# A change to a kernel

A Trainium2 kernel in raw Bass. Each change is traced through the code before it is run; then its result is given, and at the end why.

## The inputs

From the reference program:

~~~python
kernel_name = 'mk_seq_preln_d1_jaxref_r4_11a00e'
~~~

The reference program's inputs, by name, type and shape:

~~~text
L0_attn_x: float32 [2, 2048, 1024]
L0_attn_Wq_d: float32 [1024, 12]
L0_attn_bq_d: float32 [12]
L0_attn_W_qk: float32 [12, 128]
L0_attn_b_qk: float32 [128]
L0_attn_Wkv_d: float32 [1024, 4]
L0_attn_bkv_d: float32 [4]
L0_attn_Wv_u: float32 [4, 1024]
L0_attn_bv_u: float32 [1024]
L0_attn_Wo: float32 [1024, 1024]
L0_attn_bo: float32 [1024]
L0_ffn_lora_A: float32 [8, 16, 1024]
L0_ffn_lora_B: float32 [8, 1024, 16]
L0_ffn_W: float32 [1024, 1024]
L0_ffn_bias: float32 [1024]
L0_ffn_lora_weights: float32 [8]
~~~

## The kernel

This version passes the check below. Parts that the changes do not touch are left out, as marked.

~~~python
from contextlib import ExitStack
import concourse.bass as bass
from concourse import mybir
F32 = mybir.dt.float32
F32R = mybir.dt.float32r
BF16 = mybir.dt.bfloat16
I32 = mybir.dt.int32
ALU = mybir.AluOpType
ACT = mybir.ActivationFunctionType
AX = mybir.AxisListType
P = 128
N = 512
def build_block(nc, x, wq_d, bq_d, w_qk, b_qk, wkv_d, bkv_d, wv_u, bv_u, wo, bo,
                lora_a, lora_b, w_ffn, bias_ffn, lora_w, out):
    B, S, D = x.shape
    QL = wq_d.shape[1]
    L = wkv_d.shape[1]
    H = w_qk.shape[1] // L
# ... lines 19 to 22 left out
    SCALE = L ** -0.5
    BOUND_LIMIT = 30.0
    T = B * S
    CHUNKS = T // N
    CB = S // N
    TT = N // P
    KT = S // P
# ... lines 30 to 42 stand in the diff
        def sem(name):
            return ctx.enter_context(nc.semaphore(name))
        ps = ctx.enter_context(nc.psum_tensor("ps", [P, 8, N], F32))
# ... lines 46 to 51 stand in the diff
        down_bias = sb("down_bias", [P, 1], F32)
        wqk_sb = sb("wqk_sb", [P, P], F32)
# ... lines 54 to 66 stand in the diff
        AREA = 2 * KB * D
        area_at = nc.sbuf_base
        area = sb("area", [P, AREA], F32)
        w_eff = nc.alloc_sbuf_tensor_at("w_eff", [P, 2, KB, D], F32R, offset=area_at)
        q_f32 = area[:, 0:T]
# ... lines 72 to 87 stand in the diff
        recip = sb("recip", [P, TT, 4, 4], F32)
        y = sb("y", [P, TT, D], F32)
        xn = sb("xn", [P, TT, D], F32)
# ... lines 91 to 98 stand in the diff
        small = sb("small", [P, 512], F32)
        shift_min = sb("shift_min", [P, B + 1], F32)
        tight_f = sb("tight_f", [1, 1], F32)
        tight = sb("tight", [1, 1], I32)
        row_max = sb("row_max", [P, TT, H], F32)
# ... lines 104 to 108 left out
        wkv_in = small[:, 0:KB * L].rearrange("p (k n) -> p k n", k=KB)
        wq_in = small[:, 32:32 + KB * QL].rearrange("p (k n) -> p k n", k=KB)
        coef = small[:, 136:137]
        wvbv_t = small[:, 144:144 + G4 * L + G4]
        wv_t = wvbv_t[:, 0:G4 * L].rearrange("p (g n) -> p g n", g=G4)
        bv_col = wvbv_t[:, G4 * L:G4 * L + G4]
        bias_row = small[0:1, 192:192 + P]
        bkv_row = small[0:1, 320:320 + L]
        bq_row = small[0:1, 330:330 + QL]
        bv_rows = small[0:G4, 384:384 + P]
        w_in = sem("w_in")
        lora_in = sem("lora_in")
# ... lines 121 to 128 stand in the diff
        prep_ps = sem("prep_ps")
# ... lines 130 to 138 left out
        lat_ready = sem("lat_ready")
        q_ps = sem("q_ps")
        caug_ps = sem("caug_ps")
        caug_ready = sem("caug_ready")
# ... lines 143 to 149 stand in the diff
        bound_w_ps = sem("bound_w_ps")
# ... lines 151 to 154 left out
        shift_stored = sem("shift_stored")
# ... lines 156 to 159 left out
        m_loaded = sem("m_loaded")
# ... lines 161 to 167 left out
        m_stored = sem("m_stored")
        m_reloaded = sem("m_reloaded")
        q_loaded = [sem("q_loaded0"), sem("q_loaded1")]
        s_ready = sem("s_ready")
        exp_done = sem("exp_done")
        pv_done = sem("pv_done")
# ... lines 174 to 186 left out
        block = ctx.enter_context(nc.Block())
# ... lines 188 to 198 stand in the diff
        SUMS, SHARED = 6, 7
        TILE_STEPS = 2 + 3 * KB
        TURN_AT = 18 + 2 * TILE_STEPS
        TILE_AT = [18, 18 + TILE_STEPS, TURN_AT + 2, TURN_AT + 2 + TILE_STEPS]
        STORE_AT = [min(-(-(at + TILE_STEPS) // KT), G4 - 1) for at in TILE_AT]
        LOAD_AT = [min(g + 1, G4 - 1) for g in STORE_AT]
        PREP_LORA, PREP_VO, PREP_PART, PREP_BIAS, PREP_W = 2, 4, 6, 8, 10
        PREP_ALL = PREP_W + 4 * KB
        @block.sync
        def _(sp):
            for s in START_AT_2:
                sp.sem_inc(s, START)
            for slot in range(2):
                sp.sem_inc(q_stored[slot], Q_STORES)
            def first_tiles(half):
                for t in range(TT):
                    sp.dma_start(x_tiles[half][:, t, :], x_t[half * TT + t]).then_inc(x_in[half][t], 16)
# ... lines 216 to 221 stand in the diff
            sp.dma_start(bqk_sb[:, 0:1], b_qk.rearrange("(p a) -> p a", a=1)).then_inc(w_in, 16)
            first_tiles(1)
            sp.dma_start(bv_rows, bv_u.rearrange("(g p) -> g p", p=P)).then_inc(lora_in, 16)
            sp.dma_start(coef, lora_w.rearrange("(n a b) -> n a b", a=1, b=1).to_broadcast([NL, RANK, 1])
                         ).then_inc(lora_in, 16)
            sp.dma_start(attn_bias[:, :], bo.rearrange("(a n) -> a n", a=1).to_broadcast([P, D])).then_inc(lora_in, 16)
            sp.dma_start(ffn_bias[:, :], bias_ffn.rearrange("(a n) -> a n", a=1).to_broadcast([P, D])).then_inc(lora_in, 16)
# ... lines 229 to 232 left out
                    sp.dma_start(x_tiles[half][:, t, :], x_t[(c + 2) * TT + t]).then_inc(x_in[half][t], 16)
# ... lines 234 to 240 stand in the diff
                for half in range(2):
                    load_tiles(i * 2 + half, half)
                    store_q(i * 2 + half - 2, half)
            def store_shifts(b):
                sp.wait_ge(shift_split, b + 1)
# ... lines 246 to 263 stand in the diff
            store_shifts(1)
            for slot in range(2):
                sp.wait_ge(q_stored[slot], Q_STORES * (1 + CHUNKS // 2))
            sp.wait_ge(shift_stored, SHIFTS)
            sp.wait_ge(tight_ok, 1)
            with sp.If(sp.value_load(tight[:, :], min_val=0, max_val=1) < 1):
                with sp.Fori(0, CHUNKS) as c:
                    with sp.Fori(0, G4) as g:
                        load_q(c, g, 1, m_loaded)
                        sp.wait_ge(m_read, 1)
# ... lines 274 to 283 stand in the diff
            for a in range(KB):
# ... lines 285 to 303 left out
            def beside_attention(c, first, last):
                for g in range(G4):
                    if not (first and g == 0):
                        sp.wait_ge(s_ready, PAIRS * (c * G4 + g))
# ... lines 308 to 317 left out
                    for t in range(TT):
                        if g == LOAD_AT[t]:
                            load_x(c, t, first)
# ... lines 321 to 326 left out
            for t in range(TT):
# ... lines 328 to 333 stand in the diff
                               pattern=[[-1, P]], channel_multiplier=1).then_inc(const_ok, 1)
# ... lines 335 to 357 stand in the diff
                    pool.wait_ge(x_back[t], (c + 1) * 16)
                    pool.tensor_tensor(y[:, t, :], y[:, t, :], attn_bias[:, :], ALU.add).then_inc(xb_ready, 1)
                for t in range(TT):
                    pool.wait_ge(xn_ready, (CHUNKS + c) * TT + t + 1)
                    pool.tensor_tensor(y[:, t, :], y[:, t, :], ffn_bias[:, :], ALU.add).then_inc(yb_ready, 1)
        @block.scalar
        def _(act):
            act.sem_inc(down_done, KB)
# ... lines 366 to 374 left out
            def move_latents(c, slot):
                act.wait_ge(lat_split, START + c - 1)
# ... lines 377 to 379 left out
            def move_products(c, slot, rounds):
# ... lines 381 to 384 left out
                act.wait_ge(q_stored[slot], Q_STORES * (rounds + 1))
# ... lines 386 to 396 left out
            def move_chunk(c, slot, rounds, first=False, last=False):
                for kb in range(KB):
# ... lines 399 to 401 left out
                    if kb in (0, 2, 4, 5) and not last:
                        if kb == 0 and not first:
                            act.wait_ge(t_ready, START + c * KB)
                        normalise(c + 1, 1 - slot, (0, 2, 4, 5).index(kb))
                    if kb == 4 and not first:
                        move_latents(c - 1, 1 - slot)
                    if kb == KB - 1 and not first:
                        move_products(c - 1, 1 - slot, rounds)
# ... lines 410 to 416 stand in the diff
                    move_chunk(i * 2 + half + 1, 1 - half, i)
            move_chunk(CHUNKS - 1, 1, CHUNKS // 2 - 1, last=True)
# ... lines 419 to 422 left out
            with act.If(act.value_load(tight[:, :], min_val=0, max_val=1) < 1):
                with act.Fori(0, CHUNKS) as c:
                    nc.scalar.activation(lat[:, 0, :], q_f32[:, bass.ds(c * N, N)], ACT.Abs).then_inc(m_abs, 1)
# ... lines 426 to 445 stand in the diff
        @block.tensor
        def _(pe):
# ... lines 448 to 450 left out
            nc.tensor.matmul(ps[:, 7, 0:1], bias_row, ones[0:1, 0:1], start=True, stop=True).then_inc(bias_ps, 1)
            pe.wait_ge(down_ok, 3)
            def turn_x(c, slot, kb):
                if kb >= 4:
                    pe.wait_ge(t_moved, START + c * KB + kb - 3)
                for t in range(TT):
                    last = nc.tensor.transpose(ps[:, kb % 4, bass.ts(t, P)], xn_tiles[slot][:, t, bass.ts(kb, P)], ident[:, :])
                last.then_inc(t_ready, 1)
# ... lines 459 to 465 left out
            def sum_parts(c):
                pe.wait_ge(part_ready, START + c + 1)
                pe.wait_ge(lat_ready, START + c)
                nc.tensor.matmul(ps[:, 5, :], spread[:, :], down_part[:, :], start=True, stop=True).then_inc(spread_ps, 1)
            def use_latents(c, slot):
                pe.wait_ge(lat_ready, START + c + 1)
                pe.wait_ge(caug_ready, START + c)
                for t in range(TT):
# ... lines 474 to 480 stand in the diff
                nc.tensor.matmul(ps[:, 5, 0:1], sel_latent[:, :], c_maxb[:, b:b + 1], start=True, stop=True
                                 ).then_inc(bound_w_ps, 1)
            def bounds(b):
                pe.wait_ge(bound_w_ready, b + 1)
                for j in range(CB):
                    last = nc.tensor.matmul(ps[32 * j:32 * j + H, b, :], bound_w[:, b, :], q_abs[:, b * CB + j, :],
                                            start=True, stop=True)
                last.then_inc(bound_ps, 1)
            def stage1(c, slot, first=False, beside=None):
# ... lines 490 to 518 left out
            nc.tensor.matmul(ps[0:1, 7, 0:P], shift_min[:, B:B + 1], ident[:, :], start=True, stop=True).then_inc(tight_ps, 1)
            pe.wait_ge(tight_ok, 1)
            with pe.If(pe.value_load(tight[:, :], min_val=0, max_val=1) < 1):
# ... lines 522 to 536 stand in the diff
                            pe.drain().then_inc(m_read, 1)
                        pe.wait_ge(m_abs, 1)
                        pe.sem_inc(m_abs, -1)
                        nc.tensor.matmul(ps[0:H, 6, :], bound_w[:, b, :], lat[:, 0, :], start=True, stop=False).then_inc(m_used, 1)
                        for t in range(TT):
                            last = nc.tensor.matmul(ps[0:H, 6, bass.ts(t, P)], row_max[:, t, :], ident[:, :],
# ... lines 543 to 549 stand in the diff
                pe.wait_ge(lora_in, LORA_IN)
                for g in range(G4):
                    nc.tensor.transpose(ps[:, SHARED, bass.ts(g, L)], wv_in[:, bass.ts(g, P)], ident[0:L, 0:L])
                nc.tensor.transpose(ps[:, SHARED, G4 * L:G4 * L + G4], bv_rows, ident[0:G4, 0:G4]).then_inc(prep_ps, 1)
            def turn_lora(m):
                free_bank(m)
                for a in range(4):
                    last = nc.tensor.transpose(ps[:, SHARED, bass.ts(a, P)],
                                               lora_b_sb[:, (m - PREP_LORA) * 4 + a].rearrange("p n r -> p (n r)"), ident[:, :])
                last.then_inc(prep_ps, 1)
            def times_wo(m, weights, odd):
# ... lines 561 to 564 left out
                for g in range(odd, G4, 2):
                    i = g // 2
                    last = nc.tensor.matmul(ps[32 * i:32 * i + 32, SHARED, :], weights[:, g, :],
                                            w_stage[half][:, g // 2, bass.ts(g % 2, N)], start=(odd == 0), stop=(odd == 1))
                if odd == 1:
                    last.then_inc(prep_ps, 1)
# ... lines 571 to 574 left out
            def turn_w(k):
# ... lines 576 to 580 left out
                for a in range(4):
                    last = nc.tensor.transpose(ps[:, SHARED, bass.ts(a, P)], w_stage[half][:, a, bass.ts(kb, P)], ident[:, :])
                last.then_inc(prep_ps, 1)
            def lora_update(k):
                free_bank(PREP_W + 2 * k + 1)
                nc.tensor.matmul(ps[:, SHARED, :], lora_a_sb[:, bass.ts(k % KB, P)],
                                 lora_bt[:, bass.ts(k // KB, N)], start=True, stop=True).then_inc(prep_ps, 1)
            def prepare(g, kt):
                if g == 0 and kt == 7:
                    turn_values()
                if g == 0 and kt in (9, 12):
                    turn_lora(PREP_LORA + kt // 12)
                if g == 1 and kt % 2 == 0:
                    times_wo(PREP_VO + kt // 4, lv if kt < 8 else bv_wide, kt // 2 % 2)
                if g == 2 and kt in (4, 8):
                    sum_bias(PREP_BIAS + kt // 8)
                k, step = divmod((g - 3) * KT + kt, 5)
                if g >= 3 and step == 0:
# ... lines 599 to 620 stand in the diff
                pe.wait_ge(o_moved, 2 * c + half + 1)
                for t in range(TT):
                    last = nc.tensor.transpose(ps[:, SHARED, bass.ts(t, P)], o_sb[:, bass.ts(t, P)], ident[:, :])
                last.then_inc(o_turned, 1)
            THREE = ((0, 0), (0, 1), (1, 0))
            def turn_back(p):
                pe.wait_ge(o_normed, (p + 1) * 2)
                for t in range(TT):
                    last = nc.tensor.transpose(ps[:, SHARED, bass.ts(t, P)], o_q[:, t, :], ident[:, :])
                last.then_inc(o_back, 1)
            def project(p, t, n, bank):
                for i, (a, b) in enumerate(THREE):
                    last = nc.tensor.matmul(ps[:, bank, :], o_t[:, a, bass.ts(t, P)], w_vo[:, b, bass.ts(n, N)],
                                            start=(i == 0), stop=(i == 2))
                last.then_inc(proj_ready, 1)
            def turn_xn(p, t, u, bank):
                pe.wait_ge(xn_ready, (CHUNKS + p) * TT + t + 1)
                for a in range(4):
                    last = nc.tensor.transpose(ps[:, bank, bass.ts(a, P)], xn[:, t, bass.ts(4 * u + a, P)], ident[:, :])
                last.then_inc(t_ready, 1)
            def dense(p, t, half, kb, bank):
                for i, (a, b) in enumerate(THREE):
                    last = nc.tensor.matmul(ps[:, bank, :], xn_t[:, t % 2, a, kb, :], w_eff[:, b, kb, bass.ts(half, N)],
                                            start=(kb + i == 0), stop=(kb == KB - 1 and i == 2))
                if kb == KB - 1:
# ... lines 646 to 656 stand in the diff
                    project(p, t, n, SHARED)
                for t in range(TT):
                    step = g * KT + kt - TILE_AT[t]
                    if step == 0:
                        if t == 2:
                            pe.wait_ge(o_normed, 2 * c + 1)
                        elif t:
# ... lines 664 to 668 left out
                    elif 3 <= step < TILE_STEPS and step % 3 < 2:
                        half, kb = divmod((step - 3) // 3 * 2 + step % 3, KB)
                        if kb == 0 and half == 0:
                            pe.wait_ge(t_moved, START + CHUNKS * KB + (p * TT + t + 1) * 2)
                        elif kb == 0:
                            pe.wait_ge(ffn_moved, START + (p * TT + t) * 2 + 1)
                        dense(p, t, half, kb, SHARED)
# ... lines 676 to 694 stand in the diff
                            pe.wait_ge(prep_ok, PREP_W + 8)
                            turn_o(c, 0)
                        if not first and g * KT + kt == TURN_AT:
                            pe.wait_ge(ffn_moved, START + ((c - 1) * TT + 2) * 2)
                            turn_o(c, 0)
                        if first:
                            prepare(g, kt)
                        else:
                            dense_beside(c, g, kt)
# ... lines 704 to 706 left out
                attention(c, 0, 0)
# ... lines 708 to 714 stand in the diff
            pe.wait_ge(exp_done, CHUNKS * G4 * PAIRS)
# ... lines 716 to 742 left out
        def _(dve):
            class Chain:
                def __init__(self, s):
                    self.sem, self.n = s, 0
                def put(self, ins):
                    self.n += 1
                    ins.then_inc(self.sem, 1)
                def wait(self):
                    dve.wait_ge(self.sem, self.n)
                def then(self, ins):
                    self.put(ins)
                    self.wait()
                def end(self):
                    self.wait()
                    dve.sem_inc(self.sem, -self.n)
# ... lines 758 to 760 left out
            def deviations(ch, slot=0, tiles=range(TT)):
# ... lines 762 to 770 left out
                for _ in range(3):
                    ch.then(nc.vector.scalar_tensor_tensor(out=a, in0=r, scalar=-0.5, in1=r, op0=ALU.mult, op1=ALU.mult))
                    ch.then(nc.vector.tensor_tensor(a, a, v, ALU.mult))
                    ch.then(nc.vector.scalar_tensor_tensor(out=r, in0=a, scalar=1.5, in1=r, op0=ALU.add, op1=ALU.mult))
                ch.end()
            def normalise(tiles=range(TT)):
                for t in tiles:
                    nc.vector.tensor_scalar(xn[:, t, :], y[:, t, :], mv[:, t, 0:1], nw[:, 0, 3, t:t + 1],
# ... lines 779 to 785 stand in the diff
                    ch.then(nc.vector.tensor_reduce(smallest, shift, AX.X, ALU.min))
# ... lines 787 to 796 stand in the diff
                ch.end()
                nc.vector.tensor_tensor(low, bank_part, high.bitcast(F32), ALU.subtract).then_inc(moved, 1)
            def statistics(rounds, half):
# ... lines 800 to 804 left out
                nc.vector.scalar_tensor_tensor(out=nw[:, half, 2, :], in0=mv[:, :, 0], scalar=-1.0, in1=nw[:, half, 3, :],
                                               op0=ALU.mult, op1=ALU.mult).then_inc(norm_ready, 1)
            def split_latents(c, slot, meanwhile=None):
# ... lines 808 to 826 stand in the diff
                dve.wait_ge(bound_w_ps, b + 1)
                nc.vector.tensor_scalar(bound_w[:, b, :], head_of_row[:, :], ps[:, 5, 0:1], None, ALU.mult
                                        ).then_inc(bound_w_ready, 1)
            def judge():
                nc.vector.tensor_reduce(shift_min[:, B:B + 1], shift_min[:, 0:B], AX.X, ALU.min).then_inc(min_ready, 1)
                dve.wait_ge(tight_ps, 1)
                ch = Chain(v_set)
                ch.then(nc.vector.tensor_reduce(tight_f[:, :], ps[0:1, 7, 0:P], AX.X, ALU.min))
                ch.end()
                nc.vector.tensor_scalar(tight[:, :], tight_f[:, :], -BOUND_LIMIT, None, ALU.is_ge).then_inc(tight_ok, 1)
                dve.wait_ge(first_shift, PARTS * 16)
                dve.wait_ge(shift_stored, SHIFTS_0)
            dve.wait_ge(const_ok, 4)
            ch = Chain(v_set)
            ch.put(nc.vector.memset(bias_row, 0.0))
# ... lines 842 to 861 stand in the diff
            ch.end()
            dve.sem_inc(down_ok, 1)
            dve.wait_ge(bias_ps, 1)
# ... lines 865 to 871 stand in the diff
# ... lines 872 to 875 left out
            dve.wait_ge(lat_split, START + CB)
# ... lines 877 to 891 left out
            with dve.If(dve.value_load(tight[:, :], min_val=0, max_val=1) < 1):
                dve.wait_ge(shift_stored, SHIFTS)
                with dve.Fori(0, CHUNKS) as c:
                    with dve.Fori(0, G4) as g:
                        for u in range(4 * TT):
                            dve.wait_ge(m_scores, u + 1)
                            nc.vector.tensor_reduce(row_max[:, u % TT, bass.ds(g * 4 + u // TT, 1)],
                                                    ps[:, 4 * (u % 2):4 * (u % 2) + KT // 4, :], AX.XY, ALU.max
                                                    ).then_inc(m_max, 1)
                        dve.sem_inc(m_scores, -4 * TT)
# ... lines 902 to 907 stand in the diff
            ch.put(nc.vector.memset(lv[:, :, :], 0.0))
            ch.put(nc.vector.memset(bv_wide[:, :, :], 0.0))
            ch.wait()
            ch.end()
            dve.wait_ge(prep_ok, 1)
            for g in range(G4):
                for h in range(4):
                    at = 16 * (g % 2) + L * h
                    nc.vector.tensor_copy(lv[32 * h:32 * h + 32, g, at:at + L], wv_t[32 * h:32 * h + 32, g, :])
            nc.vector.tensor_copy(bv_wide[:, :, 0:1], bv_col.unsqueeze(2)).then_inc(prep_ok, 1)
            for half in range(2):
                m = PREP_LORA + half
                dve.wait_ge(prep_ps, m)
                nc.vector.tensor_scalar(lora_bt[:, bass.ts(half, N)], ps[:, SHARED, :], coef, LORA_SCALE,
                                        ALU.mult, ALU.mult).then_inc(prep_ok, 1)
# ... lines 923 to 926 left out
            for half in range(2):
                m = PREP_PART + half
                dve.wait_ge(prep_ps, m)
                nc.vector.tensor_copy(part_f[:, m % 2, :], ps[:, SHARED, :]).then_inc(prep_ok, 1)
            for half in range(2):
                m = PREP_BIAS + half
                dve.wait_ge(prep_ps, m)
                nc.vector.tensor_tensor(attn_bias[:, bass.ts(half, N)], ps[:, SHARED, :], attn_bias[:, bass.ts(half, N)],
                                        ALU.add).then_inc(prep_ok, 1)
            def move_w(k):
                m, kb, cols = PREP_W + 2 * k, k % KB, bass.ts(k // KB, N)
# ... lines 938 to 946 left out
            def move_o(c, half, first=False):
                dve.wait_ge(pv_done, (c * 2 + half + 1) * 4 * KT)
# ... lines 949 to 951 left out
            def norm_o(c, half):
# ... lines 953 to 956 left out
                nc.vector.reciprocal(recip[:, :, :, :], turned[:, :, :, :, L]).then_inc(v_rec, 1)
                dve.wait_ge(v_rec, c * 2 + half + 1)
                for t in range(TT):
                    last = nc.vector.tensor_tensor(
                        o_q[:, t, 64 * half:64 * half + 64].rearrange("p (g h d) -> p h g d", h=4, d=L),
                        turned[:, t, :, :, 0:L], recip[:, t, :, :].unsqueeze(3).to_broadcast([P, 4, 4, L]), ALU.mult)
                last.then_inc(o_normed, 1)
# ... lines 964 to 1049 left out
~~~

## The check

Each version is built for the chip and then run in the instruction-level simulator with its race detector on. The run must end, and the outputs must be finite and agree with the reference within bounds. A version can fail by a data race, a semaphore race, a deadlock, NaN or inf, wrong values, a read of memory that it has not written, or a refusal by the build. The simulator fills memory that was never written with NaN and refuses most reads of bytes that still belong to an earlier tile.

## Change 1, to the kernel above

~~~diff
--- before.py
+++ after.py
@@ -30,13 +30,16 @@
     KB = D // P
     G4 = H // 4
     W5 = L + 1
-    PARTS = 3
+    PROBS = 3
+    PARTS = 2
     ROWS = PARTS * W5
-    QROW = 96
+    TILE = 32
+    KEYS = PARTS * ROWS
+    QROW = 3 * TILE + KEYS
     assert H * L == P and NL * RANK == P and D == 2 * N and HD == 32
     x_t = x.rearrange("b s d -> (b s) d").rearrange("(t p) d -> t p d", p=P)
     out_t = out.rearrange("b s d -> (b s) d").rearrange("(t p) d -> t p d", p=P)
-    qd = nc.dram_tensor("q_parts", [H, ROWS, T], BF16, kind="Internal").ap()
+    qd = nc.dram_tensor("q_parts", [H, ROWS, T], F32, kind="Internal").ap()
     with ExitStack() as ctx:
         def sb(name, shape, dt):
             return ctx.enter_context(nc.sbuf_tensor(name, shape, dt))
@@ -46,6 +49,7 @@
         ident = sb("ident", [P, P], F32)
         ones = sb("ones", [P, P], F32)
         head_of_row = sb("head_of_row", [P, H], F32)
+        less_high = sb("less_high", [P, 1], F32)
         w_down = sb("w_down", [P, KB, 32], F32)
         fold = sb("fold", [P, 32], F32)
         spread = sb("spread", [P, P], F32)
@@ -54,13 +58,17 @@
         bqk_sb = sb("bqk_sb", [P, 2], F32)
         sel_latent = sb("sel_latent", [P, P], F32)
         lora_a_sb = sb("lora_a_sb", [P, D], F32)
+        lora_bt_at = nc.sbuf_base
         lora_bt = sb("lora_bt", [P, D], F32)
+        shift_f = nc.alloc_sbuf_tensor_at("shift_f", [P, 2, N], F32, offset=lora_bt_at)
         lv = sb("lv", [P, G4, 32], F32)
         bv_wide = sb("bv_wide", [P, G4, 32], F32)
         attn_bias = sb("attn_bias", [P, D], F32)
         ffn_bias = sb("ffn_bias", [P, D], F32)
         w_vo = sb("w_vo", [P, 2, D], F32R)
+        o_t_at = nc.sbuf_base
         o_t = sb("o_t", [P, 2, N], F32R)
+        shift_parts = nc.alloc_sbuf_tensor_at("shift_parts", [P, PARTS, N], F32R, offset=o_t_at)
         xn_t_at = nc.sbuf_base
         xn_t = sb("xn_t", [P, 2, 2, KB, P], F32R)
         q_abs = nc.alloc_sbuf_tensor_at("q_abs", [P, CHUNKS, N], F32, offset=xn_t_at)
@@ -72,16 +80,16 @@
         xn_b = area[:, T:T + TT * D].rearrange("p (t d) -> p t d", t=TT)
         xt_b = area[:, T + TT * D:T + 2 * TT * D].rearrange("p (t d) -> p t d", t=TT)
         x_turned = area[:, T + 2 * TT * D:T + 2 * TT * D + KB * N].rearrange("p (k n) -> p k n", k=KB)
-        key_t = sb("key_t", [P, T], BF16)
+        key_t = sb("key_t", [P, T], F32R)
         CW = 3 * W5
         c_wide = sb("c_wide", [P, T // P, CW + 32], F32)
-        q_in = sb("q_in", [P, 2, 4, N], BF16)
+        q_in = sb("q_in", [P, 2, N], F32R)
         probs_at = nc.sbuf_base
-        probs = sb("probs", [P, 2, 4 * N], F32)
+        probs = sb("probs", [P, PROBS, 4 * N], F32)
         lat = nc.alloc_sbuf_tensor_at("lat", [P, 2, N], F32, offset=probs_at)
         down_part = nc.alloc_sbuf_tensor_at("down_part", [P, N], F32, offset=probs_at + 4 * 2 * N)
-        part_b = nc.alloc_sbuf_tensor_at("part_b", [P, 2, N], BF16, offset=probs_at + 4 * 3 * N)
-        q_parts = nc.alloc_sbuf_tensor_at("q_parts_sb", [P, 2, PARTS, N], BF16, offset=probs_at + 4 * 4 * N)
+        part_b = nc.alloc_sbuf_tensor_at("part_b", [P, N], F32R, offset=probs_at + 4 * 3 * N)
+        q_parts = nc.alloc_sbuf_tensor_at("q_parts_sb", [P, 2, PARTS, N], F32R, offset=probs_at + 4 * 4 * N)
         part_f = sb("part_f", [P, 2, N], F32)
         o_sb = sb("o_sb", [P, N], F32)
         o_q = sb("o_q", [P, TT, H * L], F32)
@@ -91,8 +99,6 @@
         stats = sb("stats", [P, TT, 2, 6], F32)
         mv = sb("mv", [P, TT, 2], F32)
         nw = sb("nw", [P, 2, 4, TT], F32)
-        shift_f = sb("shift_f", [P, 2, N], F32)
-        shift_parts = sb("shift_parts", [P, PARTS, N], BF16)
         c_max = sb("c_max", [P, CHUNKS], F32)
         c_maxb = sb("c_maxb", [P, B], F32)
         bound_w = sb("bound_w", [P, B, H], F32)
@@ -121,8 +127,8 @@
         stage_in = [sem("stage_in0"), sem("stage_in1")]
         const_ok = sem("const_ok")
         zero_ok = sem("zero_ok")
+        wqk_zero = sem("wqk_zero")
         pool_zero = sem("pool_zero")
-        q_zero = sem("q_zero")
         bias_ps = sem("bias_ps")
         down_ok = sem("down_ok")
         v_set, v_ln, v_lat, v_shift, v_rec, v_hi = (sem(n) for n in ("v_set", "v_ln", "v_lat", "v_shift", "v_rec", "v_hi"))
@@ -143,7 +149,6 @@
         lat_split = sem("lat_split")
         q_read = sem("q_read")
         q_here = [sem("q_here0"), sem("q_here1")]
-        p_own = sem("p_own")
         q_split = sem("q_split")
         q_stored = [sem("q_stored0"), sem("q_stored1")]
         abs_ready = sem("abs_ready")
@@ -188,11 +193,14 @@
         W_IN = 6 * 16
         LORA_IN = (6 + KB) * 16
         PAIRS = 2 * KT
+        STEPS = G4 * KT
+        BEHIND = 2
         UNITS = 2 * TT
         START = 2
         START_AT_2 = (t_moved, lat_ready, caug_ready, q_read, lat_split, caug_ps, q_ps, part_ready, spread_ps,
                       t_ready, ffn_moved, y_ready, proj_ready, o_back, ffn_ready)
         Q_STORES = 16 * PARTS
+        Q_LOADS = 16 * 4
         SHIFTS = 16 * PARTS * (CHUNKS - 1)
         SHIFTS_0 = 16 * PARTS * (CB - 1)
         SCORE_SLOTS = 3
@@ -216,6 +224,7 @@
             first_tiles(0)
             sp.dma_start(wkv_in, wkv_d.rearrange("(k p) n -> p k n", p=P)).then_inc(w_in, 16)
             sp.dma_start(wq_in, wq_d.rearrange("(k p) n -> p k n", p=P)).then_inc(w_in, 16)
+            sp.wait_ge(wqk_zero, 1)
             sp.dma_start(wqk_sb[QROW:QROW + QL, :], w_qk).then_inc(w_in, 16)
             sp.dma_start(bq_row, bq_d.rearrange("(a n) -> a n", a=1)).then_inc(w_in, 16)
             sp.dma_start(bkv_row, bkv_d.rearrange("(a n) -> a n", a=1)).then_inc(w_in, 16)
@@ -234,7 +243,7 @@
             def store_q(c, slot):
                 sp.wait_ge(q_split, c + 1)
                 for k in range(PARTS):
-                    sp.dma_start(qd[:, k * W5:k * W5 + L, bass.ds(c * N, N)], q_parts[:, slot, k, :]).then_inc(q_stored[slot], 16)
+                    sp.dma_start(qd[:, k * W5:k * W5 + L, bass.ds(c * N, N)], q_parts[:, slot, k, :].bitcast(F32)).then_inc(q_stored[slot], 16)
             for half in range(2):
                 load_tiles(half, half)
             with sp.Fori(1, CHUNKS // 2 - 1) as i:
@@ -246,18 +255,17 @@
                 for j in range(CB):
                     for k in range(PARTS):
                         sp.dma_start(qd[:, k * W5 + L, (b * CB + j) * N:(b * CB + j + 1) * N],
-                                     shift_parts[32 * j:32 * j + H, k, :]
+                                     shift_parts[32 * j:32 * j + H, k, :].bitcast(F32)
                                      ).then_inc(first_shift if b + j == 0 else shift_stored, 16)
             def load_q(c, g, slot, done):
-                src = qd[bass.ds(g * 4, 4), :, bass.ds(c * N, N)].rearrange("h r n -> r h n")
-                for j in range(PARTS):
-                    sp.dma_start(q_in[32 * j:32 * j + ROWS, slot], src).then_inc(done, 16)
+                for h in range(4):
+                    src = qd[bass.ds(g * 4 + h, 1), :, bass.ds(c * N, N)].to_broadcast([PARTS, ROWS, N])
+                    sp.dma_start(q_in[TILE * h:TILE * h + KEYS, slot, :].bitcast(F32), src).then_inc(done, 16)
             for c in (CHUNKS - 4, CHUNKS - 3):
                 store_q(c, c % 2)
             store_shifts(0)
             sp.wait_ge(q_stored[0], Q_STORES * (CHUNKS // 2))
             sp.wait_ge(first_shift, PARTS * 16)
-            sp.wait_ge(q_zero, 1)
             load_q(0, 0, 0, q_loaded[0])
             for c in (CHUNKS - 2, CHUNKS - 1):
                 store_q(c, c % 2)
@@ -274,10 +282,10 @@
                         sp.sem_inc(m_read, -1)
                     sp.wait_ge(m_split, c + 1)
                     for k in range(PARTS):
-                        sp.dma_start(qd[:, k * W5 + L, bass.ds(c * N, N)], shift_parts[0:H, k, :]).then_inc(m_stored, 16)
+                        sp.dma_start(qd[:, k * W5 + L, bass.ds(c * N, N)], shift_parts[0:H, k, :].bitcast(F32)).then_inc(m_stored, 16)
                     sp.wait_ge(m_stored, PARTS * 16)
                     sp.sem_inc(m_stored, -PARTS * 16)
-                sp.wait_ge(q_loaded[0], PARTS * 16)
+                sp.wait_ge(q_loaded[0], Q_LOADS)
                 load_q(0, 0, 0, m_reloaded)
             sp.wait_ge(t_ready, START + CHUNKS * KB)
             sp.dma_start(wv_in, wv_u).then_inc(lora_in, 16)
@@ -328,6 +336,7 @@
                 sp.wait_ge(out_done[t], CHUNKS * 16)
         @block.gpsimd
         def _(pool):
+            pool.memset(wqk_sb[:, :], 0.0).then_inc(wqk_zero, 1)
             pool.memset(ident[:, :], 0.0).then_inc(pool_zero, 1)
             pool.wait_ge(pool_zero, 1)
             pool.affine_select(out=ident[:, :], in_=ident[:, :], compare_op=ALU.not_equal, fill=1.0, base=0,
@@ -335,23 +344,14 @@
             pool.memset(ones[:, :], 1.0).then_inc(const_ok, 1)
             pool.memset(w_down[:, :, :], 0.0).then_inc(const_ok, 1)
             pool.memset(spread[:, :], 0.0).then_inc(const_ok, 1)
-            pool.memset(key_t[:, :], 0.0).then_inc(zero_ok, 1)
             pool.memset(c_wide[:, :, :], 0.0).then_inc(zero_ok, 1)
-            pool.memset(q_in[:, :, :, :], 0.0).then_inc(q_zero, 1)
             with pool.Fori(0, CHUNKS // 2) as i:
                 for slot in range(2):
                     cols = bass.ds((i * 2 + slot) * N, N)
-                    rest, parts = part_f[:, 1, :], q_parts[:, slot]
+                    parts = q_parts[:, slot].bitcast(F32)
                     pool.wait_ge(q_here[slot], 2)
-                    pool.tensor_tensor(rest, q_f32[:, cols], parts[:, 0, :], ALU.subtract).then_inc(p_own, 1)
-                    pool.wait_ge(p_own, 1)
-                    pool.tensor_copy(parts[:, 1, :], rest).then_inc(p_own, 1)
-                    pool.wait_ge(p_own, 2)
-                    pool.tensor_tensor(parts[:, 2, :], rest, parts[:, 1, :], ALU.subtract).then_inc(p_own, 1)
-                    pool.wait_ge(p_own, 3)
                     pool.sem_inc(q_here[slot], -2)
-                    pool.sem_inc(p_own, -3)
-                    pool.sem_inc(q_split, 1)
+                    pool.tensor_tensor(parts[:, 1, :], q_f32[:, cols], parts[:, 0, :], ALU.subtract).then_inc(q_split, 1)
             pool.wait_ge(prep_ok, PREP_W)
             with pool.Fori(0, CHUNKS) as c:
                 for t in range(TT):
@@ -410,7 +410,7 @@
             for t in range(TT):
                 normalise(0, 0, t)
             act.wait_ge(down_ok, 3)
-            act.wait_ge(zero_ok, 2)
+            act.wait_ge(zero_ok, 1)
             move_chunk(0, 0, 0, first=True)
             with act.Fori(0, CHUNKS // 2 - 1) as i:
                 for half in range(2):
@@ -426,20 +426,21 @@
                     act.wait_ge(m_used, 1)
                     act.sem_inc(m_used, -1)
             def exps(c, first):
-                for g in range(G4):
-                    for kt in range(KT):
-                        for pair in range(2):
-                            i = 2 * kt + pair
-                            act.wait_ge(s_ready, (c * G4 + g) * PAIRS + i + 1)
-                            if first and g == 0 and i == 2:
-                                for slot in range(2):
-                                    act.wait_ge(q_stored[slot], Q_STORES * (1 + CHUNKS // 2))
-                            if pair == 0 and not (first and g == 0 and kt < 2):
-                                act.wait_ge(pv_done, (c * G4 + g) * KT + kt - 1)
-                            nc.scalar.activation(probs[:, kt % 2, bass.ts(pair, 2 * N)],
-                                                 ps[:, 2 * (i % SCORE_SLOTS):2 * (i % SCORE_SLOTS) + 2, :]
-                                                 .rearrange("p a n -> p (a n)"),
-                                                 ACT.Exp).then_inc(exp_done, 1)
+                for step in range(STEPS):
+                    for pair in range(2):
+                        i = 2 * step + pair
+                        act.wait_ge(s_ready, c * 2 * STEPS + i + 1)
+                        if pair == 0 and first and step == 1:
+                            for slot in range(2):
+                                act.wait_ge(q_stored[slot], Q_STORES * (1 + CHUNKS // 2))
+                        if pair == 0 and step >= PROBS:
+                            act.wait_ge(pv_done, c * STEPS + step - PROBS + 1)
+                        elif pair == 0 and step < STEPS % PROBS and not first:
+                            act.wait_ge(pv_done, c * STEPS + step - STEPS % PROBS + 1)
+                        nc.scalar.activation(probs[:, step % PROBS, bass.ts(pair, 2 * N)],
+                                             ps[:, 2 * (i % SCORE_SLOTS):2 * (i % SCORE_SLOTS) + 2, :]
+                                             .rearrange("p a n -> p (a n)"),
+                                             ACT.Exp).then_inc(exp_done, 1)
             exps(0, True)
             with act.Fori(1, CHUNKS) as c:
                 exps(c, False)
@@ -474,7 +475,7 @@
                     last = nc.tensor.transpose(ps[:, 6, bass.ts(t, P)], lat[:, slot, bass.ts(t, P)], ident[:, :])
                 last.then_inc(caug_ps, 1)
                 pe.wait_ge(q_read, START + c)
-                nc.tensor.matmul(ps[:, 7, :], wqk_sb[QROW:QROW + QL, :], lat[QROW:QROW + QL, slot, :], start=True, stop=True
+                nc.tensor.matmul(ps[:, 7, :], wqk_sb[96:P, :], lat[96:P, slot, :], start=True, stop=True
                                  ).then_inc(q_ps, 1)
             def largest(b):
                 pe.wait_ge(c_max_ready, b + 1)
@@ -522,15 +523,16 @@
                 for b in range(B):
                     with pe.Fori(b * CB, (b + 1) * CB) as c:
                         with pe.Fori(0, G4):
-                            pe.wait_ge(m_loaded, PARTS * 16)
-                            pe.sem_inc(m_loaded, -PARTS * 16)
+                            pe.wait_ge(m_loaded, Q_LOADS)
+                            pe.sem_inc(m_loaded, -Q_LOADS)
                             for u in range(4 * TT):
                                 if u >= 2:
                                     pe.wait_ge(m_max, u - 1)
                                 for n in range(KT // 4):
                                     last = nc.tensor.matmul(ps[:, 4 * (u % 2) + n, :],
-                                                            q_in[:, 1, u // TT, bass.ts(u % TT, P)],
-                                                            key_t[:, b * S + n * N:b * S + (n + 1) * N], start=True, stop=True)
+                                                            q_in[TILE * (u // TT):TILE * (u // TT) + KEYS, 1, bass.ts(u % TT, P)],
+                                                            key_t[TILE * (u // TT):TILE * (u // TT) + KEYS,
+                                                                  b * S + n * N:b * S + (n + 1) * N], start=True, stop=True)
                                 last.then_inc(m_scores, 1)
                             pe.wait_ge(m_max, 4 * TT)
                             pe.sem_inc(m_max, -4 * TT)
@@ -543,7 +545,7 @@
                                                     start=False, stop=(t == TT - 1))
                         last.then_inc(m_sum_ps, 1)
                         pe.wait_ge(m_split, c + 1)
-                pe.wait_ge(m_reloaded, PARTS * 16)
+                pe.wait_ge(m_reloaded, Q_LOADS)
             def free_bank(m):
                 pe.wait_ge(prep_ok, m)
             def turn_values():
@@ -599,22 +601,25 @@
                     turn_w(k)
                 if g >= 3 and step == 2:
                     lora_update(k)
-            def scores(c, b, g, kt, pair, first):
-                i, at = 2 * kt + pair, 2 * ((2 * kt + pair) % SCORE_SLOTS)
-                if i >= SCORE_SLOTS:
-                    pe.wait_ge(exp_done, (c * G4 + g) * PAIRS + i - SCORE_SLOTS + 1)
-                elif i < 2 and not (first and g == 0):
-                    pe.wait_ge(exp_done, (c * G4 + g) * PAIRS - 1 + i)
-                for h in (0, 1):
-                    last = nc.tensor.matmul(ps[:, at + h, :], key_t[:, bass.ts(b * KT + kt, P)], q_in[:, g % 2, 2 * pair + h, :],
-                                            start=True, stop=True)
-                last.then_inc(s_ready, 1)
-            def values(c, b, g, kt):
+            def scores(c, b, step, first):
+                g, kt = divmod(step, KT)
+                if step:
+                    pe.wait_ge(exp_done, 2 * (c * STEPS + step) - 1)
+                elif not first:
+                    pe.wait_ge(exp_done, 2 * c * STEPS)
+                for h in range(4):
+                    at = 2 * ((2 * step + h // 2) % SCORE_SLOTS) + h % 2
+                    last = nc.tensor.matmul(ps[:, at, :], key_t[TILE * h:TILE * h + KEYS, bass.ts(b * KT + kt, P)],
+                                            q_in[TILE * h:TILE * h + KEYS, g % 2, :], start=True, stop=True)
+                    if h % 2:
+                        last.then_inc(s_ready, 1)
+            def values(c, b, step):
+                g, kt = divmod(step, KT)
                 at = CW - W5 * (g % 4)
-                pe.wait_ge(exp_done, (c * G4 + g) * PAIRS + 2 * kt + 2)
+                pe.wait_ge(exp_done, 2 * (c * STEPS + step) + 2)
                 for h in range(4):
                     last = nc.tensor.matmul(ps[32 * h:32 * h + 32, SUMS, :], c_wide[:, b * KT + kt, at:at + 32],
-                                            probs[:, kt % 2, bass.ts(h, N)], start=(kt == 0 and g % 4 == 0),
+                                            probs[:, step % PROBS, bass.ts(h, N)], start=(kt == 0 and g % 4 == 0),
                                             stop=(kt == KT - 1 and g % 4 == 3))
                 last.then_inc(pv_done, 1)
             def turn_o(c, half):
@@ -646,11 +651,11 @@
                     last.then_inc(ffn_ready, 1)
             def dense_beside(c, g, kt):
                 p = c - 1
-                if g == 0 and kt == 4:
+                if g == 0 and kt == BEHIND + 3:
                     turn_back(p)
-                if g == 0 and 6 <= kt < 6 + 2 * TT:
-                    t, n = divmod(kt - 6, 2)
-                    if kt == 6:
+                if g == 0 and BEHIND + 5 <= kt < BEHIND + 5 + 2 * TT:
+                    t, n = divmod(kt - BEHIND - 5, 2)
+                    if t == 0 and n == 0:
                         pe.wait_ge(o_t_ready, p + 1)
                     else:
                         pe.wait_ge(y_ready, START + (p * TT + t) * 2 + n)
@@ -676,19 +681,17 @@
             def attention(c, b, b_before=None):
                 first = b_before is None
                 for g in range(G4):
-                    pe.wait_ge(q_loaded[g % 2], (c * (G4 // 2) + g // 2 + 1) * 16 * PARTS)
+                    pe.wait_ge(q_loaded[g % 2], (c * (G4 // 2) + g // 2 + 1) * Q_LOADS)
                     for kt in range(KT):
-                        for pair in range(2):
-                            scores(c, b, g, kt, pair, first)
-                        if kt == 0 and g:
-                            values(c, b, g - 1, KT - 1)
-                        elif kt == 0 and not first:
-                            values(c - 1, b_before, G4 - 1, KT - 1)
-                        elif kt:
-                            if kt == 1 and g % 4 == 0 and not (first and g == 0):
+                        step = g * KT + kt
+                        scores(c, b, step, first)
+                        if step >= BEHIND:
+                            if (step - BEHIND) % (4 * KT) == 0 and not (first and g == 0):
                                 pe.wait_ge(o_moved, 2 * c + g // 4)
-                            values(c, b, g, kt - 1)
-                        if kt == 2 and g == 0 and not first:
+                            values(c, b, step - BEHIND)
+                        elif not first:
+                            values(c - 1, b_before, STEPS + step - BEHIND)
+                        if kt == BEHIND + 1 and g == 0 and not first:
                             pe.wait_ge(ffn_moved, START + (c - 1) * TT * 2)
                             turn_o(c - 1, 1)
                         if first and kt == 3 and g == 4:
@@ -708,7 +711,8 @@
             attention(CB, 1, 0)
             with pe.Fori(CB + 1, CHUNKS) as c:
                 attention(c, 1, 1)
-            values(CHUNKS - 1, B - 1, G4 - 1, KT - 1)
+            for step in range(STEPS - BEHIND, STEPS):
+                values(CHUNKS - 1, B - 1, step)
             p = CHUNKS - 1
             turn_o(p, 1)
             turn_back(p)
@@ -779,7 +783,7 @@
                                             ALU.subtract, ALU.mult).then_inc(xn_ready, 1)
             def split_shift(rows, bank, done, smallest=None, then=None):
                 ch = Chain(v_shift)
-                shift, shift_r = shift_f[0:rows, 0, :], shift_f[0:rows, 1, :]
+                shift = shift_f[0:rows, 0, :]
                 parts = shift_parts[0:rows]
                 ch.then(nc.vector.tensor_scalar(shift, ps[0:rows, bank, :], -1.0, None, ALU.mult))
                 if smallest is not None:
@@ -787,10 +791,8 @@
                 if then:
                     then()
                 ch.then(nc.vector.tensor_copy(parts[:, 0, :], shift))
-                ch.then(nc.vector.tensor_tensor(shift_r, shift, parts[:, 0, :], ALU.subtract))
-                ch.then(nc.vector.tensor_copy(parts[:, 1, :], shift_r))
                 ch.end()
-                nc.vector.tensor_tensor(parts[:, 2, :], shift_r, parts[:, 1, :], ALU.subtract).then_inc(done, 1)
+                nc.vector.tensor_tensor(parts[:, 1, :], shift, parts[:, 0, :].bitcast(F32), ALU.subtract).then_inc(done, 1)
             def split_three_pass(high, low, bank_part, moved):
                 ch = Chain(v_hi)
                 ch.then(nc.vector.tensor_copy(high, bank_part))
@@ -808,19 +810,16 @@
                 ch = Chain(v_lat)
                 cols = bass.ds(c * N, N)
                 src = lat[:, slot, :]
+                dve.wait_ge(lat_split, START + c)
                 dve.wait_ge(lat_ready, START + c + 1)
-                ch.put(nc.vector.tensor_copy(part_b[0:96, 0, :], src[0:96, :]))
+                ch.put(nc.vector.tensor_copy(part_b[:, :], src))
                 ch.put(nc.vector.tensor_reduce(c_max[:, bass.ds(c, 1)], src, AX.X, ALU.max, apply_absolute_value=True))
-                ch.put(nc.vector.tensor_copy(key_t[0:32, cols], src[0:32, :]))
                 ch.wait()
+                ch.end()
                 if meanwhile:
                     meanwhile()
-                ch.then(nc.vector.tensor_tensor(part_f[0:96, 0, :], src[0:96, :], part_b[0:96, 0, :], ALU.subtract))
-                ch.put(nc.vector.tensor_copy(key_t[32:64, cols], part_f[32:64, 0, :]))
-                ch.then(nc.vector.tensor_copy(part_b[64:96, 1, :], part_f[64:96, 0, :]))
-                ch.end()
-                nc.vector.tensor_tensor(key_t[64:96, cols], part_f[64:96, 0, :], part_b[64:96, 1, :], ALU.subtract
-                                        ).then_inc(lat_split, 1)
+                nc.vector.scalar_tensor_tensor(out=key_t[:, cols], in0=part_b[:, :].bitcast(F32), scalar=less_high[:, 0:1], in1=src,
+                                               op0=ALU.mult, op1=ALU.add).then_inc(lat_split, 1)
             def largest(b):
                 nc.vector.tensor_reduce(c_maxb[:, b:b + 1], c_max[:, bass.ts(b, CB)], AX.X, ALU.max).then_inc(c_max_ready, 1)
             def weigh(b):
@@ -842,20 +841,23 @@
             ch.put(nc.vector.tensor_copy(sel_latent[:, :].rearrange("p (h d) -> p h d", d=L),
                                          ident[:, 0:L].unsqueeze(1).to_broadcast([P, H, L])))
             ch.put(nc.vector.tensor_reduce(head_of_row[:, :], ident[:, :].rearrange("p (h d) -> p h d", d=L), AX.X, ALU.add))
+            ch.put(nc.vector.tensor_reduce(less_high[:, :], ident[:, :].rearrange("p (h r) -> p h r", r=TILE)[:, :, ROWS:KEYS],
+                                           AX.XY, ALU.add))
             ch.put(nc.vector.tensor_reduce(fold[:, :], ident[:, :].rearrange("p (i m) -> p m i", m=32), AX.X, ALU.add))
             ch.wait()
-            for j in range(PARTS):
-                ch.put(nc.vector.tensor_copy(spread[:, 32 * j:32 * j + 16], fold[:, 0:16]))
+            for h in range(4):
+                ch.put(nc.vector.tensor_copy(spread[:, TILE * h:TILE * h + KEYS].rearrange("p (i d) -> p i d", d=W5)[:, :, 0:L],
+                                             fold[:, 0:L].unsqueeze(1).to_broadcast([P, KEYS // W5, L])))
             ch.put(nc.vector.tensor_copy(spread[:, QROW:QROW + QL], fold[:, 16:16 + QL]))
             statistics(1, 0)
             dve.wait_ge(w_in, W_IN)
             ch.put(nc.vector.tensor_scalar(bqk_sb[:, 1:2], bqk_sb[:, 0:1], SCALE, None, ALU.mult))
-            for i in range(PARTS):
-                ch.put(nc.vector.tensor_copy(w_down[:, :, W5 * i:W5 * i + L], wkv_in))
-                for j in range(PARTS):
-                    col = 32 * j + W5 * i
-                    ch.put(nc.vector.tensor_copy(bias_row[:, col:col + L], bkv_row))
-                ch.put(nc.vector.memset(bias_row[:, W5 * i + L:W5 * i + W5], 1.0))
+            ch.put(nc.vector.tensor_scalar(less_high[:, :], less_high[:, :], -1.0, None, ALU.mult))
+            ch.put(nc.vector.tensor_copy(w_down[:, :, 0:L], wkv_in))
+            for h in range(4):
+                for i in range(KEYS // W5):
+                    ch.put(nc.vector.tensor_copy(bias_row[:, TILE * h + W5 * i:TILE * h + W5 * i + L], bkv_row))
+                ch.put(nc.vector.memset(bias_row[:, TILE * h:TILE * h + ROWS].rearrange("p (i d) -> p i d", d=W5)[:, :, L:W5], 1.0))
             ch.put(nc.vector.tensor_copy(w_down[:, :, 16:16 + QL], wq_in))
             ch.put(nc.vector.tensor_copy(bias_row[:, QROW:QROW + QL], bq_row))
             ch.wait()
@@ -865,7 +867,6 @@
             nc.vector.tensor_copy(down_bias[:, :], ps[:, 7, 0:1]).then_inc(down_ok, 1)
             dve.sem_inc(down_ok, 1)
             statistics(1, 1)
-            dve.wait_ge(zero_ok, 2)
             dve.wait_ge(xn_ready, TT)
             statistics(2, 0)
             with dve.Fori(0, CHUNKS // 2 - 2) as i:
@@ -902,6 +903,7 @@
                     dve.wait_ge(m_sum_ps, 1)
                     dve.sem_inc(m_sum_ps, -1)
                     split_shift(H, 6, m_split)
+            dve.wait_ge(shift_stored, SHIFTS)
             dve.wait_ge(prep_ps, 1)
             nc.vector.tensor_copy(wvbv_t, ps[:, SHARED, 0:G4 * L + G4]).then_inc(prep_ok, 1)
             ch = Chain(v_set)
~~~

### Trace

1. Hunks in order.
- Constants: `PROBS = 3`, `PARTS = 2`, `TILE = 32`, `KEYS`, `QROW = 3 * TILE + KEYS`; `qd` becomes F32.
- New `less_high`; `shift_f` aliases `lora_bt`; `shift_parts` (F32R) aliases `o_t`.
- `key_t`, `q_in`, `part_b`, `q_parts` become F32R; `probs` gets 3 slots.
- Semaphores: `wqk_zero` added; `q_zero`, `p_own` removed; `STEPS`, `BEHIND`, `Q_LOADS = 64`.
- SP: wait on `wqk_zero`; bitcast stores; `load_q` issues four broadcast DMAs.
- Pool: memset of `wqk_sb`; memsets of `key_t`, `q_in` removed; split in one subtraction.
- ACT: `zero_ok` 1; `exps` runs over `step`, slots and banks counted per chunk.
- PE: q matmul on partitions 96..127; row-tiled scores; `values` two steps behind; `turn_o` and `dense_beside` one step later.
- DVE: two-part splits, new `spread`, `bias_row`, `less_high`; `zero_ok` wait removed; unconditional `shift_stored` wait.

2. Sizes. `wkv_in` spans `KB * L` columns before column 32, and `D == 2 * N` gives KB = 8, so L ≤ 4; `at = 16 * (g % 2) + L * h` with four heads gives L = 4, H = 32, G4 = 8, W5 = 5. ROWS = 10, KEYS = 20, QROW = 116. `bounds` writes `32 * j` for j < CB, and the fallback uses `KT // 4` of four banks: CB = 4, KT = 16 fits. `CHUNKS - 4 == CB` style use of `store_shifts(0)` fits B = 2, CHUNKS = 8. STEPS = 128, PAIRS = 32, STEPS % 3 = 2. QL ≤ 12 must hold for 116 + QL ≤ 128, though `bq_row` and `w_down[..., 16:16 + QL]` allow up to 16.

3. Is `wqk_sb[96:P]` written? The Pool memset zeroes all of it, the DMA into rows 116.. waits `wqk_zero`. `lat[96:P]` comes from `spread`, all 128 partitions; rows 96..115 hold latents, multiplied by zero weights. Finite, and the product is unchanged. Start partition 96 is a legal tile row.

4. Key layout. Per tile, key rows 0..9 carry high parts (F32R rounding on write of `src + 0 * high`), rows 10..19 carry `src - high` through `less_high = -1`. `q_in` rows are [qh, sh, ql, sl] twice. The bias ones sit only at rows 4 and 9; rows 14 and 19 have zero `spread` columns and zero bias. The sum is (qh+ql)(kh+kl) + sh + sl. `values` reads `c_wide` built from transposed `lat`, whose columns 0..4 keep latent plus one; that copy is in left-out lines. `less_high` is reduced before `ch.wait()` and negated after it. All 128 rows of `key_t` are written by the `scalar_tensor_tensor`, so the removed memset is not needed; `q_in` is read only on the 20 loaded rows per tile.

5. Score banks inside a chunk. Step s writes slots (2s)%3 and (2s+1)%3, one bank per head, so four row tiles go to four different banks. The earlier users are i = 2s−3 and 2s−2. The wait `exp_done ≥ 2(c·128+s) − 1` covers local exps 0..2s−2. Step 1: slots 2, 0; wait base+1 covers exp 0 on slot 0; slot 2's last user is in the previous chunk, covered by step 0's wait `2 * c * STEPS`, all exps of that chunk. Step 127: slots 254%3 = 2, 255%3 = 0; wait base+253 covers exp 252. ACT reads slot i%3, which matches `at`.

6. `probs` slots. Step s ≥ 3 waits `pv_done ≥ base + s − 2`, values of step s−3, same slot. Across chunks: steps 125, 126, 127 use slots 2, 0, 1. Step 0 waits base − 1, values 126 (slot 0). Step 1 waits base, values 127 (slot 1). Step 2 uses slot 2, last read by values 125, covered by step 0's wait earlier in ACT's stream. Cycle test: PE issues scores(c,0), values(c−1,126), scores(c,1) waits exp_done base2+1, which needs exp(c,0,0), which needs values 126, already issued. exp step 1 needs values 127, issued after scores(c,1). No cycle.

7. Aliases of `probs`, first chunk. Slot 0 is bytes 0..8192: `lat` 0..4096, `down_part` 4096..6144, `part_b` 6144..8192. `q_parts` is 2·2·512·4 = 8192 bytes from 8192, exactly slot 1; the `q_stored` wait stands before step 1, pair 0. Slot 2 has no alias. `part_b` is last read by the instruction that raises `lat_split`, a wait chain PE needs for `key_t` anyway.

8. `part_b` reuse. The new `dve.wait_ge(lat_split, START + c)` waits for chunk c−1's final instruction: `lat_split` is 2 plus chunks done, so 2 + c is met after chunk c−1. For c = 0 it needs SP's initial increment. Closed.

9. Pool split. `sem_inc(q_here, -2)` now precedes the subtraction. Can the next producer increment early? ACT rewrites `q_parts[slot]` only after `q_stored[slot]`, which follows `q_split`, which follows the subtraction, issued after the decrement. The second contributor to `q_here` is in left-out lines. The first part is written by ACT lines left out, now into an F32R tile.

10. Removed `dve.wait_ge(zero_ok, 2)`. It guarded `key_t`'s memset, now gone, and `c_wide`'s. ACT keeps `zero_ok ≥ 1` before `move_products`, which appears to own `c_wide`; that write is not printed.

11. `shift_f` over `lora_bt`, `shift_parts` over `o_t`. Both are DVE writes. `lora_bt` is written after `prep_ps` waits; `shift_f`'s last reader is the instruction raising `done`. The new `dve.wait_ge(shift_stored, SHIFTS)` follows stores that wait `shift_split`, so main-path reads are complete, and `judge` waits `first_shift`. SHIFTS = 16·2·7 = 224: batch 0 gives 3·2 stores, batch 1 gives 4·2, 14·16 = 224. `o_t` is first written after attention of chunk 0. On the fallback path PE waits `m_reloaded`, after SP's `m_stored` wait, so `prep_ps` orders it.

12. `load_q`. Source `[1, 10, N]` broadcast to `[2, 10, N]`, destination 20 partitions, both F32, no cast; the Trainium skill, DMA: Bandwidth & Descriptors, permits a repeating source. Four DMAs give 64 = `Q_LOADS`. SP's overwrite of a slot waits `s_ready ≥ PAIRS·(c·G4+g)`, and `s_ready` still rises twice per step, on h = 1 and 3, matmuls completing in order. Shapes differ in rank only, 10240 elements each side.

13. SUMS bank. The `o_moved` wait falls at step−2 = 0 or 64: value 2c at step 2, 2c+1 at step 66 (g = 4). values(c−1,127) is issued at step 1, so step 2's wait can be met. `turn_o(c-1, 1)` at kt 3, `turn_back` at 5, projections at 7..14, tile steps from 18, `TURN_AT` = 70 > 66. In the first chunk `turn_o` at step 67 follows values 63 at step 65. The tail issues values 126 and 127.

14. Space per partition: `key_t` +8192, `q_in` −4096, `probs` +8192, shift buffers −7168, net about +5 KiB. The total is not formed here. F32R matmuls on 20-row tiles at 32-aligned starts, fed through F32 bitcasts: the Trainium skill does not say whether the build accepts DMA-written or Pool-written data as F32R operands; the Pool result passes through DRAM first.

15. No certain fault follows from the printed lines. Open risks, in order met: a build refusal over space, QL, the broadcast DMA or F32R operands; then an ordering gap on an alias. The riskiest access is the exp write into `probs` slot 1 over `q_parts`, closed by the `q_stored` wait at step 1, with `shift_stored` closing the `o_t` alias. The forecast is a pass.

Verdict before the run: it passes the check (chance of passing: 62 in 100).

### Result

The version passed the check. It also gave the right result on a Trainium2 chip.

## Why change 1 passed

A near version failed with a data race:

~~~text
RaceCondition: Single-core race (core 0)
WRITE(part_b_55) without proper synchronization with prior op READ(part_b_55) which is DVE instruction #252, but this WRITE is only synchronized with DVE instructions through #251.
Prior Instruction I-13132 : DVE TensorScalarPtr out=[dt.float32r@key_t_set+2048:[[4096, 128], [1, 512]]] in=[dt.float32@part_b_55_set:[[512, 128], [1, 512]], dt.float32@less_high_set:[[1, 128], [1, 1]], dt.float32@lat_53_set:[[1024, 128], [1, 512]]] op0=AluOpType.mult reverse0=False op1=AluOpType.add reverse1=False apply_transpose=False is_tensor_scalar_addr=False is_scalar_tensor_tensor=True is_tensor_tensor_scan=False negate_second_output=False  update:S[lat_split]++1
[cut]
~~~

From that version to this one:

~~~diff
--- before.py
+++ after.py
@@ -811,4 +811,5 @@
                 cols = bass.ds(c * N, N)
                 src = lat[:, slot, :]
+                dve.wait_ge(lat_split, START + c)
                 dve.wait_ge(lat_ready, START + c + 1)
                 ch.put(nc.vector.tensor_copy(part_b[:, :], src))
~~~

The fragile place is the reuse of `part_b` in `split_latents`. The rewritten function ends with the `scalar_tensor_tensor` that reads `part_b[:, :].bitcast(F32)` and raises `lat_split`. It stands after `ch.end()`, so no wait of that chain covers it. The next chunk starts with `tensor_copy(part_b[:, :], src)` into the same single buffer.

The line `dve.wait_ge(lat_split, START + c)` orders the two. `lat_split` starts at 2 and gains 1 per chunk, so it reaches 2 + c only once chunk c−1's reader has completed.

The near version lacks only that line. Its message names the pair. The prior READ of `part_b_55` is I-13132, which writes `key_t`, reads `less_high` and `lat`, and carries `update:S[lat_split]++1`. It is DVE instruction #252, and the WRITE was synchronized only through #251. The writer is cut from the message; the only write to `part_b` in the printed code is `tensor_copy(part_b[:, :], src)`, before which the added wait stands.

The rule comes from the message: on VectorE a write must be synchronized with an earlier read of the same bytes, even though both run on one engine. In the old code, `part_b[0:96, 0, :]` was read under `ch.then`. The last instruction read `part_b[64:96, 1, :]`, and its next writer came after a chain wait. The Trainium skill, VectorE: DVE Perf Modes, measures stale data for same-engine read-after-write. Harm on a chip from this write-after-read: not run.

The trace in hindsight. Step 8 decided it: it named the reuse of `part_b` and closed it with `lat_split` reaching 2 + c. Step 15 ranked the `probs` slot over `q_parts` as riskiest, while the near version failed on `part_b`. Step 2 inferred CB, KT, B and CHUNKS from fit; the message's `key_t` row of 4096 elements confirms T = 4096, hence CHUNKS = 8. Steps 4, 9 and 10 rested on left-out lines for `c_wide` and `q_here`. The pass and the chip run settle the doubts over SBUF space, QL ≤ 12, the broadcast DMA in `load_q` and the F32R operands.

To carry over. When a rewrite moves the last reader of a scratch buffer outside a semaphore chain, check that the next trip's first write to that buffer comes after a wait that covers that reader (here one on the semaphore that reader increments) or after an explicit drain, even when both run on VectorE.
